# A change to a kernel

A Trainium2 kernel in Tile for eight cores. Each change is traced through the code before it is run; then its result is given, and at the end why.

## The inputs

From the reference program:

~~~python
kernel_name = 'mk_early_fusion_d1_tok_img1024_r4_8daf4b'
~~~

The reference program's inputs, by name, type and shape, before any split over the cores:

~~~text
x: bfloat16 [32, 3, 96, 96]
txt: bfloat16 [32, 32, 256]
L0_tok_ln1_g: bfloat16 [768]
L0_tok_ln1_b: bfloat16 [768]
L0_tok_W_proj: bfloat16 [768, 256]
L0_tok_b_proj: bfloat16 [256]
L0_tok_ln2_g: bfloat16 [256]
L0_tok_ln2_b: bfloat16 [256]
L0_tok_cls_token: bfloat16 [1, 1, 256]
L0_tok_pos_emb: bfloat16 [1, 37, 256]
L0_attn_q_w: bfloat16 [16, 64, 256]
L0_attn_q_b: bfloat16 [16, 1, 64]
L0_attn_k_w: bfloat16 [16, 64, 256]
L0_attn_k_b: bfloat16 [16, 1, 64]
L0_attn_v_w: bfloat16 [16, 64, 256]
L0_attn_v_b: bfloat16 [16, 1, 64]
L0_attn_l_w: bfloat16 [256, 1024]
L0_attn_l_b: bfloat16 [1, 256]
L0_ffn_w_g: bfloat16 [256, 8]
L0_ffn_c_fc: bfloat16 [8, 256, 1024]
L0_ffn_c_proj: bfloat16 [8, 1024, 256]
~~~

## The kernel

This version passes the check below.

~~~python
from contextlib import ExitStack
from concourse import bass, mybir
BF = mybir.dt.bfloat16
F32 = mybir.dt.float32
U32 = mybir.dt.uint32
ACT = mybir.ActivationFunctionType
ALU = mybir.AluOpType
AX = mybir.AxisListType
PSUM = bass.MemoryType.PSUM
D = 256
NI = 4
S = 69
H = 16
E = 8
C = 128
CAP = 690
EPS = 1e-5
GROUPS = [list(range(8))]
P = 128
T = 3
R = 92
def input_shard_spec():
    ax = ("core_a", "core_b", "hbm")
    return {"x": (ax, None, None, None), "txt": (ax, None, None)}
def kernel(tc, ins, outs):
    with ExitStack() as ctx:
        _body(tc, tc.nc, {k: t[:] for k, t in ins.items()}, outs[0][:], ctx)
def _body(tc, nc, ins, out, ctx):
    pid = nc.gpsimd.partition_id()
    cst = ctx.enter_context(tc.tile_pool(name="cst", bufs=1))
    wk = ctx.enter_context(tc.tile_pool(name="wk", bufs=3))
    ms = ctx.enter_context(ExitStack())
    pas = ctx.enter_context(ExitStack())
    pa = pas.enter_context(tc.tile_pool(name="pa", bufs=1))
    psA = ctx.enter_context(ExitStack())
    mm = psA.enter_context(tc.tile_pool(name="mm", bufs=3, space=PSUM))
    sgp = psA.enter_context(tc.tile_pool(name="sgp", bufs=2, space=PSUM))
    def pair(shape=(P, 2, 512), dt=F32):
        return mm.tile(list(shape), dt, name="pp", tag="pp")
    def bank(shape=(P, 512), dt=F32):
        return sgp.tile(list(shape), dt, name="sg", tag="sg")
    ms.enter_context(tc.manual_schedule())
    sync, act, vec, pool, pe_ = nc.sync, nc.scalar, nc.vector, nc.gpsimd, nc.tensor
    xv = ins["x"].rearrange("b c (h p) v -> c b h (p v)", p=16)
    xs = pa.tile([72, 1536], BF, name="xs")
    for c, eng in enumerate((sync, act, pool)):
        eng.dma_start(out=xs[c * 24:(c + 1) * 24, :], in_=xv[c])
    wp = pa.tile([P, 2, 3, D], BF, name="wp")
    sync.dma_start(out=wp[:], in_=ins["L0_tok_W_proj"].rearrange("(a q c) e -> q a (c e)", a=2, c=3))
    g1 = pa.tile([P, 2, 3], BF, name="g1")
    b1 = pa.tile([P, 2, 3], BF, name="b1")
    act.dma_start(out=g1[:], in_=ins["L0_tok_ln1_g"].rearrange("(a q c) -> q a c", a=2, c=3))
    act.dma_start(out=b1[:], in_=ins["L0_tok_ln1_b"].rearrange("(a q c) -> q a c", a=2, c=3))
    act.preload_act_table_set("natural_log_exp_and_others")
    ones = cst.tile([P, P], BF, name="ones")
    vec.memset(ones[:], 1.0)
    zr = cst.tile([P, 512], BF, name="zr")
    vec.memset(zr[:], 0.0)
    ident = cst.tile([P, P], BF, name="ident")
    pool.memset(ident[:], 1.0)
    pool.affine_select(out=ident[:], in_=ident[:], pattern=[[-1, P]], compare_op=ALU.is_equal, fill=0.0, base=0, channel_multiplier=1)
    def warm(n):
        ps = bank()
        for _ in range(n):
            pe_.matmul(ps[:], lhsT=ones[:], rhs=zr[:], start=True, stop=True)
    tr = pa.tile([66, 2, D], BF, name="tr")
    ta = pa.tile([66, 2, D], BF, name="ta")
    tv = ins["txt"].rearrange("(g a) j d -> a j g d", a=2)
    vec.memset(ta[:], 0.0)
    for a in range(2):
        sync.dma_start(out=tr[a * 33:a * 33 + 32], in_=tv[a])
        pool.dma_start(out=tr[a * 33 + 32:a * 33 + 33], in_=ins["L0_tok_cls_token"][0].unsqueeze(1).broadcast_to([1, 2, D]))
    for a in range(2):
        pool.dma_start(out=ta[a * 33 + 32:a * 33 + 33], in_=ins["L0_tok_pos_emb"][0, 0:1, :].unsqueeze(1).broadcast_to([1, 2, D]))
    pos = pa.tile([72, D], BF, name="pos")
    for a in range(2):
        pool.dma_start(out=pos[a * 36:(a + 1) * 36, :], in_=ins["L0_tok_pos_emb"][0, 1:37, :])
    def bload(name, src, p, n, eng):
        t = pa.tile([p, n], BF, name=name)
        eng.dma_start(out=t[:], in_=src.partition_broadcast(p))
        return t
    bp = pa.tile([1, D], BF, name="bp")
    act.dma_start(out=bp[:], in_=ins["L0_tok_b_proj"].unsqueeze(0))
    g2 = bload("g2", ins["L0_tok_ln2_g"], 72, D, act)
    b2 = bload("b2", ins["L0_tok_ln2_b"], 72, D, act)
    lb = bload("lb", ins["L0_attn_l_b"].rearrange("o d -> (o d)"), 72, D, sync)
    wqkv = []
    def wload(nm):
        t = pa.tile([P, 8, D], BF, name=f"w{nm}")
        sync.dma_start(out=t[:], in_=ins[f"L0_attn_{nm}_w"].rearrange("h p d -> (h p) d").rearrange("(m r) d -> r m d", r=P))
        wqkv.append(t)
    wload("q")
    wload("k")
    qb = pa.tile([P, 8], BF, name="qb")
    kb = pa.tile([P, 8], BF, name="kb")
    sync.dma_start(out=qb[:], in_=ins["L0_attn_q_b"].rearrange("(m a) o p -> (a o p) m", a=2))
    sync.dma_start(out=kb[:], in_=ins["L0_attn_k_b"].rearrange("(m a) o p -> (a o p) m", a=2))
    wload("v")
    vb = pa.tile([1, 1024], BF, name="vb")
    sync.dma_start(out=vb[:], in_=ins["L0_attn_v_b"].rearrange("h o p -> o (h p)"))
    wl = pa.tile([P, 2, 1024], BF, name="wl")
    sync.dma_start(out=wl[:], in_=ins["L0_attn_l_w"].rearrange("(a r) f -> r a f", r=P))
    wg = cst.tile([P, 2, E], BF, name="wg")
    sync.dma_start(out=wg[:], in_=ins["L0_ffn_w_g"].rearrange("(k p) e -> p k e", p=P))
    w1 = []
    w2 = []
    def eload(e):
        a = cst.tile([P, 2, 1024], BF, name=f"w1_{e}")
        b = cst.tile([P, 8, D], BF, name=f"w2_{e}")
        sync.dma_start(out=a[:], in_=ins["L0_ffn_c_fc"][e].rearrange("(k p) f -> p k f", p=P))
        sync.dma_start(out=b[:], in_=ins["L0_ffn_c_proj"][e].rearrange("(f p) d -> p f d", p=P))
        w1.append(a)
        w2.append(b)
    def rsqrt(dst, var, eps=EPS):
        act.activation(out=dst, in_=var, func=ACT.Ln, bias=eps)
        act.activation(out=dst, in_=dst, func=ACT.Exp, scale=-0.5)
    xT = pa.tile([P, 2, NI, 96], BF, name="xT")
    kT = pa.tile([P, 8, NI, 96], BF, name="kT")
    vec.memset(xT[:, :, :, S:96], 0.0)
    vec.memset(kT[:, :, :, S:96], 0.0)
    warm(7)
    xp = pa.tile([P, 2, 3, NI, 36], BF, name="xp")
    xq = pa.tile([P, 2, 3, NI, 36], BF, name="xq")
    xr = [pa.tile([72, 6, 8, 16], BF, name=f"xr{a}") for a in range(2)]
    wpg = pa.tile([P, 2, 3, D + 2], BF, name="wpg")
    g1f = pa.tile([P, 2, 3], F32, name="g1f")
    bb = pa.tile([P, 6, 72], BF, name="bb")
    pool.memset(wpg[:, :, :, D:D + 1], 1.0)
    pool.tensor_copy(out=g1f[:], in_=g1[:])
    pool.tensor_copy(out=bb[:], in_=b1[:].rearrange("p a c -> p (a c)").unsqueeze(2).broadcast_to([P, 6, 72]))
    def wscale(j, eng):
        a, c = divmod(j, 3)
        if eng is act:
            act.mul(out=wpg[:, a, c, 0:D], in_=wp[:, a, c, :], mul=g1f[:, a, c:c + 1])
        else:
            eng.tensor_scalar(out=wpg[:, a, c, 0:D], in0=wp[:, a, c, :], scalar1=g1f[:, a, c:c + 1], scalar2=None, op0=ALU.mult)
    psx = pair((P, 2, 1024), BF)
    for a in range(2):
        vec.tensor_copy(out=xr[a][:], in_=xs[:, a * 768:(a + 1) * 768].rearrange("p (y w q) -> p w y q", y=8, w=6))
        for w in range(6):
            pe_.transpose(psx[:, a, w * 72:(w + 1) * 72], xr[a][:, w].rearrange("p y q -> p (y q)"), ident[:72, :72])
    for a in range(2):
        pv = psx[:, a, 0:432].rearrange("p (w z h) -> p z h w", h=6, z=12)
        vec.tensor_copy(out=xp[:, a].rearrange("p c b (h w) -> p (c b) h w", w=6), in_=pv)
    for j, eng in enumerate((vec, vec, vec, vec, act, act)):
        wscale(j, eng)
    for a in range(2):
        act.activation(out=xq[:, a], in_=xp[:, a], func=ACT.Square)
    h = [pa.tile([72, D], F32, name=f"h{j}") for j in range(4)]
    st_ps = pair()
    z = pair()
    cols = lambda t, j, g: t[:, j // 3, j % 3, 2 * g:2 * g + 2, :].rearrange("p b s -> p (b s)")
    for j in range(6):
        pe_.matmul(st_ps[:72, 1, 0:D], lhsT=bb[:, j, :], rhs=wp[:, j // 3, j % 3, :], start=(j == 0), stop=False)
    pe_.matmul(st_ps[:72, 1, 0:D], lhsT=ones[0:1, :72], rhs=bp[:], start=False, stop=True)
    for j in range(6):
        pe_.matmul(st_ps[:72, 0, 0:D], lhsT=ones[:, :72], rhs=wpg[:, j // 3, j % 3, 0:D], start=(j == 0), stop=(j == 5))
    sT = pa.tile([72, 2, D], F32, name="sT")
    act.copy(out=sT[:], in_=st_ps[:72, :, 0:D])
    for g in range(2):
        for j in range(6):
            pe_.matmul(z[:72, g, 0:D + 1], lhsT=cols(xp, j, g), rhs=wpg[:, j // 3, j % 3, 0:D + 1], start=(j == 0), stop=(j == 5))
    sm = bank()
    for g in range(2):
        for j in range(6):
            pe_.matmul(sm[:72, g:g + 1], lhsT=cols(xq, j, g), rhs=ones[:, 0:1], start=(j == 0), stop=(j == 5))
    pb = pa.tile([72, D], F32, name="pb")
    ln = {}
    def stats(key, srcs):
        p, n = srcs[0].shape[0], len(srcs)
        st = wk.tile([R, n, 6], F32, name="st" + key)
        mv = wk.tile([R, n, 2], F32, name="mv" + key)
        rs = wk.tile([R, n], F32, name="rs" + key)
        for i, src in enumerate(srcs):
            vec.bn_stats(out=st[:p, i], in_=src)
        for i in range(n):
            vec.bn_aggr(out=mv[:p, i], in_=st[:p, i])
        rsqrt(rs[:p], mv[:p, :, 1])
        ln[key] = mv, rs
    def norm(key, i, src, dst):
        p = src.shape[0]
        mv, rs = ln[key]
        vec.tensor_scalar(out=dst, in0=src, scalar1=mv[:p, i, 0:1], scalar2=rs[:p, i:i + 1], op0=ALU.subtract, op1=ALU.mult)
    xh = {}
    def xhat(j, key):
        n = (72, 66)[j % 2]
        xh[j] = wk.tile([72, D], BF, name="xh", bufs=4)
        norm(key, j // 2, h[j][:n], xh[j][:n])
    def xtrans(kind):
        n = (72, 66)[kind]
        ps = bank((P, 2, 512), BF)
        for g in range(2):
            for k in range(2):
                pe_.transpose(ps[:, g, k * 72:k * 72 + n], xh[2 * g + kind][:n, k * P:(k + 1) * P], ident[:n, :n])
        for g in range(2):
            dst = xT[:, :, 2 * g:2 * g + 2, :]
            src = ps[:, g, 0:144].rearrange("p (k x) -> p k x", k=2)[:, :, 0:n].rearrange("p k (a b) -> p k a b", a=2)
            if kind == 0:
                vec.tensor_copy(out=dst[:, :, :, 1:37], in_=src)
            else:
                vec.tensor_copy(out=dst[:, :, :, 37:69], in_=src[:, :, :, 0:32])
                vec.tensor_copy(out=dst[:, :, :, 0:1], in_=src[:, :, :, 32:33])
    for g in range(2):
        pool.tensor_tensor(out=h[2 * g + 1][:66], in0=tr[:, g, :], in1=ta[:, g, :], op=ALU.add)
    pool.tensor_tensor(out=pb[:], in0=pos[:], in1=b2[:], op=ALU.add)
    stats("t", [h[1][:66], h[3][:66]])
    nm = wk.tile([72, 2], F32, name="nm")
    va = wk.tile([72, 2], F32, name="va")
    r1 = wk.tile([72, 2], F32, name="r1")
    vec.tensor_scalar(out=nm[:], in0=z[:72, :, D], scalar1=-1.0 / 768, scalar2=None, op0=ALU.mult)
    z1 = [wk.tile([72, D], F32, name=f"z1_{g}", bufs=1) for g in range(2)]
    zc = [wk.tile([72, D], F32, name=f"zc_{g}", bufs=1) for g in range(2)]
    vec.tensor_tensor(out=va[:], in0=nm[:], in1=nm[:], op=ALU.mult)
    vec.scalar_tensor_tensor(out=zc[0][:], in0=sT[:, 0, :], scalar=nm[:, 0:1], in1=z[:72, 0, 0:D], op0=ALU.mult, op1=ALU.add)
    vec.scalar_tensor_tensor(out=va[:], in0=sm[:72, 0:2], scalar=1.0 / 768, in1=va[:], op0=ALU.mult, op1=ALU.subtract)
    vec.scalar_tensor_tensor(out=zc[1][:], in0=sT[:, 0, :], scalar=nm[:, 1:2], in1=z[:72, 1, 0:D], op0=ALU.mult, op1=ALU.add)
    vec.tensor_scalar(out=va[:], in0=va[:], scalar1=0.0, scalar2=EPS, op0=ALU.max, op1=ALU.add)
    rsqrt(r1[:], va[:], 0.0)
    wT = [pa.tile([P, 2, 1024], BF, name=f"wT{i}") for i in range(3)]
    wps = {}
    def wtrans(i):
        wps[i] = pair((P, 2, 1024), BF)
        for k in range(2):
            for m in range(8):
                pe_.transpose(wps[i][:, k, m * P:(m + 1) * P], wqkv[i][:, m, k * P:(k + 1) * P], ident[:])
    def wevac(i, k, copy):
        copy(out=wT[i][:, k, :], in_=wps[i][:, k])
    wtrans(0)
    wtrans(1)
    wtrans(2)
    wevac(0, 0, act.copy)
    wevac(0, 1, act.copy)
    for g in range(2):
        vec.scalar_tensor_tensor(out=z1[g][:], in0=zc[g][:], scalar=r1[:, g:g + 1], in1=sT[:, 1, :], op0=ALU.mult, op1=ALU.add)
    stats("z", [z1[0][:], z1[1][:]])
    wevac(1, 0, act.copy)
    wevac(1, 1, act.copy)
    z2 = [wk.tile([72, D], F32, name=f"z2_{g}", bufs=1) for g in range(2)]
    for g in range(2):
        vec.scalar_tensor_tensor(out=z2[g][:], in0=z1[g][:], scalar=ln["z"][0][:72, g, 0:1], in1=g2[:], op0=ALU.subtract, op1=ALU.mult)
    for g in range(2):
        vec.scalar_tensor_tensor(out=h[2 * g][:], in0=z2[g][:], scalar=ln["z"][1][:72, g:g + 1], in1=pb[:], op0=ALU.mult, op1=ALU.add)
    stats("p", [h[0][:], h[2][:]])
    xhat(1, "t")
    xhat(3, "t")
    xhat(0, "p")
    xhat(2, "p")
    wevac(2, 0, act.copy)
    xtrans(1)
    xtrans(0)
    wevac(2, 1, vec.tensor_copy)
    hlc = cst.tile([R, T, D], F32, name="hlc")
    def put(src, row):
        n, o = src.shape[0], 0
        while o < n:
            t, p = divmod(row + o, R)
            c = min(n - o, R - p)
            sync.dma_start(out=hlc[p:p + c, t, :], in_=src[o:o + c])
            o += c
    eload(0)
    eload(1)
    for j in (1, 3, 0, 2):
        n = (72, 66)[j % 2]
        hl = pa.tile([72, D], F32, name=f"hl{j}")
        pool.tensor_tensor(out=hl[:n], in0=h[j][:n], in1=lb[:n], op=ALU.add)
        for a in range(2):
            row = (j // 2 * 2 + a) * S
            if j % 2 == 0:
                put(hl[a * 36:(a + 1) * 36], row + 1)
            else:
                put(hl[a * 33:a * 33 + 32], row + 37)
                put(hl[a * 33 + 32:a * 33 + 33], row)
    for e in range(2, E):
        eload(e)
    lT = pa.tile([P, 8, 2, P], BF, name="lT")
    qT = pa.tile([P, 8, NI, S], BF, name="qT")
    v = {}
    qb8 = pa.tile([P, 8], F32, name="qb8")
    kbf = pa.tile([P, 8], F32, name="kbf")
    pool.tensor_scalar(out=qb8[:], in0=qb[:], scalar1=0.125, scalar2=None, op0=ALU.mult)
    pool.tensor_copy(out=kbf[:], in_=kb[:])
    xTc = xT[:, :, :, 0:S]
    xTp = xT[:].rearrange("p k i s -> p k (i s)")
    def qk(m):
        ps = pair()
        for i in range(2):
            for k in range(2):
                pe_.matmul(ps[:, i, 0:NI * S], lhsT=wT[i][:, k, m * P:(m + 1) * P], rhs=xTc[:, k], start=(k == 0), stop=(k == 1))
        pv = ps[:, :, 0:NI * S].rearrange("p b (i s) -> p b i s", s=S)
        act.activation(out=qT[:, m], in_=pv[:, 0], func=ACT.Identity, bias=qb8[:, m:m + 1], scale=0.125)
        vec.tensor_scalar(out=kT[:, m, :, 0:S], in0=pv[:, 1], scalar1=kbf[:, m:m + 1], scalar2=None, op0=ALU.add)
    def vproj(t):
        for g in range(2):
            ps = bank()
            pe_.matmul(ps[:], lhsT=ones[0:1, :], rhs=vb[:, g * 512:(g + 1) * 512], start=True, stop=False)
            for k in range(2):
                pe_.matmul(ps[:], lhsT=xTp[:, k, t * P:(t + 1) * P], rhs=wT[2][:, k, g * 512:(g + 1) * 512], start=False, stop=(k == 1))
            for n, (i, p0, c) in enumerate(VPARTS[t]):
                v[t, i, g] = pa.tile([P, 512], BF, name=f"v{t}{i}{g}")
                if n == 0:
                    act.mul(out=v[t, i, g][:], in_=ps[:], mul=vmask[:, t, n:n + 1])
                else:
                    vec.tensor_scalar(out=v[t, i, g][:], in0=ps[:], scalar1=vmask[:, t, n:n + 1], scalar2=None, op0=ALU.mult)
    def ltrans():
        ps = pair((P, 2, 1024), BF)
        for k in range(2):
            for m in range(8):
                pe_.transpose(ps[:, k, m * P:(m + 1) * P], wl[:, k, m * P:(m + 1) * P], ident[:])
            act.copy(out=lT[:, :, k, :], in_=ps[:, k].rearrange("p (m r) -> p m r", m=8))
    PIECES = (((0, 0, 96, 0), (1, 0, 32, 96)),
              ((1, 32, 64, 0), (2, 0, 64, 64)),
              ((2, 64, 32, 0), (3, 0, 32, 32), (3, 32, 64, 64)))
    VPARTS = (((0, 0, 69), (1, 96, 32)), ((1, 0, 37), (2, 64, 64)), ((2, 0, 5), (3, 32, 69)))
    vmask = pa.tile([P, T, 2], F32, name="vmask")
    pool.memset(vmask[:], 1.0)
    for t in range(T):
        for n, (i, p0, c) in enumerate(VPARTS[t]):
            m = vmask[:, t, n:n + 1]
            if p0 > 0:
                pool.affine_select(out=m, in_=m, pattern=[[0, 1]], compare_op=ALU.is_ge, fill=0.0, base=-p0, channel_multiplier=1)
            if p0 + c < P:
                pool.affine_select(out=m, in_=m, pattern=[[0, 1]], compare_op=ALU.is_gt, fill=0.0, base=p0 + c, channel_multiplier=-1)
    cT = pa.tile([P, 8, NI * S], BF, name="cT")
    exs, en = {}, {}
    def scores(t, g):
        sp = pair()
        for a in range(4):
            m = g * 4 + a
            for (i, s0, n, p0) in PIECES[t]:
                for par in range(2):
                    r = slice(par * 64, par * 64 + 64)
                    pe_.matmul(sp[p0:p0 + n, par, a * S:(a + 1) * S], lhsT=kT[r, m, i, s0:s0 + n], rhs=qT[r, m, i, :], start=True, stop=True)
        spv = sp[:, :, 0:4 * S].rearrange("p b (a q) -> p b a q", q=S)
        mx = wk.tile([P, 2, 4], F32, name="mx")
        vec.tensor_reduce(out=mx[:], in_=spv, axis=AX.X, op=ALU.max)
        sd = wk.tile([P, 2, 4, S], F32, name="sd")
        vec.tensor_tensor(out=sd[:], in0=spv, in1=mx[:].unsqueeze(3).broadcast_to([P, 2, 4, S]), op=ALU.subtract)
        exs[t, g] = wk.tile([P, 2, 4, S], BF, name="ex", bufs=6)
        act.activation(out=exs[t, g][:], in_=sd[:], func=ACT.Exp)
    def sums(t, g):
        sm_ = wk.tile([P, 2, 4], F32, name="sum")
        vec.tensor_reduce(out=sm_[:], in_=exs[t, g][:], axis=AX.X, op=ALU.add)
        rc = wk.tile([P, 2, 4], F32, name="rc")
        vec.reciprocal(out=rc[:], in_=sm_[:])
        eng = vec if (t, g) == (0, 1) else pool
        en[t, g] = wk.tile([P, 2, 4, S], BF, name="en", bufs=6)
        eng.tensor_tensor(out=en[t, g][:], in0=exs[t, g][:], in1=rc[:].unsqueeze(3).broadcast_to([P, 2, 4, S]), op=ALU.mult)
    def context(i, g, copy):
        ts = [t for t in range(T) if (t, i, g) in v]
        cp = bank()
        for a in range(4):
            for t in ts:
                for par in range(2):
                    c = (2 * a + par) * 64
                    pe_.matmul(cp[par * 64:par * 64 + 64, a * S:(a + 1) * S], lhsT=v[t, i, g][:, c:c + 64], rhs=en[t, g][:, par, a, :], start=(t == ts[0]), stop=(t == ts[-1]))
        copy(out=cT[:, g * 4:(g + 1) * 4, i * S:(i + 1) * S], in_=cp[:, 0:4 * S].rearrange("p (a s) -> p a s", s=S))
    iot8 = cst.tile([R, E], F32, name="iot8")
    pool.iota(iot8[:], pattern=[[1, E]], base=0, channel_multiplier=0, allow_small_or_imprecise_dtypes=True)
    tri = cst.tile([R, R], BF, name="tri")
    trii = cst.tile([R, R], BF, name="trii")
    for t_, op_ in ((tri, ALU.is_gt), (trii, ALU.is_ge)):
        pool.memset(t_[:], 1.0)
        pool.affine_select(out=t_[:], in_=t_[:], pattern=[[1, R]], compare_op=op_, fill=0.0, base=0, channel_multiplier=-1)
    iot = cst.tile([R, C], BF, name="iot")
    pool.iota(iot[:], pattern=[[1, C]], base=1, channel_multiplier=0, allow_small_or_imprecise_dtypes=True)
    rm_all = cst.tile([R, 8, 8], F32, name="rm_all")
    pool.memset(rm_all[:], 1.0)
    pool.affine_select(out=rm_all[:], in_=rm_all[:], pattern=[[1, 8], [-1, 8]], compare_op=ALU.is_gt, fill=0.0, base=0, channel_multiplier=0)
    rmask = cst.tile([R, 8], F32, name="rmask")
    pool.tensor_copy(out=rmask[:], in_=rm_all[:, bass.ds(pid, 1), :].rearrange("p a b -> p (a b)"))
    h2 = cst.tile([R, T, D], F32, name="h2")
    x2 = cst.tile([R, T, D], BF, name="x2")
    top = cst.tile([R, T, 8], F32, name="top")
    tix = cst.tile([R, T, 8], U32, name="tix")
    mkb = cst.tile([R, T, 3, E], BF, name="mkb")
    def post1(lo, hi):
        op = pair()
        for t in range(lo, hi):
            for m in range(8):
                pe_.matmul(op[:R, t - lo, 0:D], lhsT=cT[:, m, t * R:(t + 1) * R], rhs=lT[:, m, :, :].rearrange("p a b -> p (a b)"), start=(m == 0), stop=(m == 7))
        for t in range(lo, hi):
            vec.tensor_tensor(out=h2[:, t], in0=op[:R, t - lo, 0:D], in1=hlc[:, t, :], op=ALU.add)
        stats(f"f{lo}", [h2[:, t] for t in range(lo, hi)])
    def post2(lo, hi):
        ps = pair((P, 2, 1024), BF)
        x2T = wk.tile([P, 2, 2, R], BF, name="x2T")
        lp = pair()
        lg = wk.tile([R, 2, E], F32, name="lg")
        for t in range(lo, hi):
            norm(f"f{lo}", t - lo, h2[:, t], x2[:, t])
            for k in range(2):
                pe_.transpose(ps[:, t - lo, k * R:(k + 1) * R], x2[:, t, k * P:(k + 1) * P], ident[:R, :R])
            act.copy(out=x2T[:, t - lo].rearrange("p k r -> p (k r)"), in_=ps[:, t - lo, 0:2 * R])
            for k in range(2):
                pe_.matmul(lp[:R, t - lo, 0:E], lhsT=x2T[:, t - lo, k, :], rhs=wg[:, k, :], start=(k == 0), stop=(k == 1))
        for t in range(lo, hi):
            vec.tensor_copy(out=lg[:, t - lo], in_=lp[:R, t - lo, 0:E])
            vec.max_with_indices(out_max=top[:, t], out_indices=tix[:, t], in_=lg[:, t - lo])
        n = hi - lo
        vec.tensor_tensor(out=mkb[:, lo:hi, 0:2, :], in0=iot8[:].unsqueeze(1).unsqueeze(1).broadcast_to([R, n, 2, E]), in1=tix[:, lo:hi, 0:2].unsqueeze(3).broadcast_to([R, n, 2, E]), op=ALU.is_equal)
        vec.tensor_tensor(out=mkb[:, lo:hi, 2, :], in0=mkb[:, lo:hi, 0, :], in1=mkb[:, lo:hi, 1, :], op=ALU.add)
    for m in range(4):
        qk(m)
    scores(2, 0)
    for m in range(4, 8):
        qk(m)
    scores(2, 1)
    vproj(2)
    sums(2, 0)
    scores(1, 0)
    vproj(1)
    sums(2, 1)
    scores(1, 1)
    sums(1, 0)
    context(3, 0, act.copy)
    vproj(0)
    scores(0, 0)
    sums(1, 1)
    context(3, 1, act.copy)
    context(2, 0, act.copy)
    scores(0, 1)
    ltrans()
    sums(0, 0)
    context(2, 1, act.copy)
    post1(2, 3)
    sums(0, 1)
    context(1, 0, act.copy)
    context(0, 0, act.copy)
    context(1, 1, act.copy)
    context(0, 1, vec.tensor_copy)
    post2(2, 3)
    post1(0, 2)
    post2(0, 2)
    sl = cst.tile([R, T, E], F32, name="sl")
    rks = cst.tile([R, T, 2, E], F32, name="rks")
    cn = pair()
    for b in range(T):
        pe_.matmul(cn[:, 0, 0:2 * E], lhsT=ones[:R, :P], rhs=mkb[:, b, 0:2, :].rearrange("p a e -> p (a e)"), start=(b == 0), stop=(b == T - 1))
    cnt = cst.tile([P, 2 * E], F32, name="cnt")
    act.copy(out=cnt[:], in_=cn[:, 0, 0:2 * E])
    every = cst.tile([P, 8, 2 * E], F32, name="every")
    with tc.collective(replica_groups=GROUPS, shared_outs=[every[:]], sems=1) as cc:
        (recv,) = cc.sems
        inc = cc.remote_dma_broadcast_einops(every[:], cnt[:], remote_sem=recv, repeat="R p f -> S p R f")
        cc.wait_inc(recv, inc, acquire=[every[:]])
    rkp = pair()
    rk = rkp[:R, 0, 0:T * 3 * E].rearrange("p (t a e) -> p t a e", t=T, a=3)
    for (lo, hi, tr_) in ((2, 3, trii), (0, 2, tri)):
        for t in range(T):
            for b in range(t + 1):
                pe_.matmul(rk[:, t, lo:hi, :].rearrange("p a e -> p (a e)"), lhsT=(tr_[:] if b == t else ones[:R, :R]), rhs=mkb[:, b, lo:hi, :].rearrange("p a e -> p (a e)"), start=(b == 0), stop=(b == t))
    vec.tensor_tensor(out=sl[:], in0=rk[:, :, 2, :], in1=mkb[:, :, 2, :], op=ALU.mult)
    ms.close()
    p2 = cst.tile([R, T, 2], F32, name="p2")
    pe = cst.tile([R, T], F32, name="pe")
    vec.tensor_tensor(out=pe[:], in0=top[:, :, 1], in1=top[:, :, 0], op=ALU.subtract)
    act.activation(out=pe[:], in_=pe[:], func=ACT.Exp)
    vec.tensor_scalar(out=p2[:, :, 1], in0=pe[:], scalar1=1.0, scalar2=None, op0=ALU.add)
    vec.reciprocal(out=p2[:, :, 0], in_=p2[:, :, 1])
    vec.tensor_tensor(out=p2[:, :, 1], in0=p2[:, :, 0], in1=pe[:], op=ALU.mult)
    vec.tensor_copy(out=rks[:], in_=rk[:, :, 0:2, :])
    psA.close()
    pas.close()
    ep = ctx.enter_context(tc.tile_pool(name="ep", bufs=3, reuse_waits="tile"))
    hp = ctx.enter_context(tc.tile_pool(name="hp", bufs=3, space=PSUM))
    yp = ctx.enter_context(tc.tile_pool(name="yp", bufs=3, space=PSUM))
    ap = ctx.enter_context(tc.tile_pool(name="ap", bufs=1, space=PSUM))
    acc = [ap.tile([R, 2, D], F32, name="acc0"), ap.tile([R, 1, D], F32, name="acc1")]
    pts, xsel, cws, hss, ws8 = {}, {}, {}, {}, cst.tile([C, E], F32, name="ws8")
    def dispatch(e):
        pt = ep.tile([R, T, C], BF, name="pt")
        for t in range(T):
            nc.vector.tensor_scalar(out=pt[:, t, :], in0=iot[:], scalar1=sl[:, t, e:e + 1], scalar2=None, op0=ALU.is_equal)
        dp = yp.tile([P, 2, C], F32, name="yps", tag="yps")
        for k in range(2):
            for t in range(T):
                nc.tensor.matmul(dp[:, k, :], lhsT=x2[:, t, k * P:(k + 1) * P], rhs=pt[:, t, :], start=(t == 0), stop=(t == T - 1))
        xsel[e] = ep.tile([P, 2, C], BF, name="xsel")
        nc.vector.tensor_copy(out=xsel[e][:], in_=dp[:])
        pts[e] = pt
    def transp(e):
        tp = yp.tile([C, T, R], BF, name="yps", tag="yps")
        for t in range(T):
            nc.tensor.transpose(tp[:, t, :], pts[e][:, t, :], ident[:R, :R])
        cws[e] = ep.tile([C, T, R], BF, name="cw")
        nc.vector.tensor_copy(out=cws[e][:], in_=tp[:])
    def up(e):
        hs = ep.tile([P, 8, C], BF, name="hs")
        for q in range(2):
            hps = hp.tile([P, 4, C], F32, name="hps")
            for f in range(4):
                for k in range(2):
                    nc.tensor.matmul(hps[:, f, :], lhsT=w1[e][:, k, (q * 4 + f) * P:(q * 4 + f + 1) * P], rhs=xsel[e][:, k, :], start=(k == 0), stop=(k == 1))
            nc.scalar.activation(out=hs[:, q * 4:q * 4 + 4, :], in_=hps[:], func=ACT.Gelu)
        hss[e] = hs
    def down(e):
        wsp = yp.tile([C, 1], F32, name="yps", tag="yps")
        for t in range(T):
            nc.tensor.matmul(wsp[:], lhsT=pts[e][:, t, :], rhs=wte[:, t, e:e + 1], start=(t == 0), stop=(t == T - 1))
        nc.vector.tensor_copy(out=ws8[:, e:e + 1], in_=wsp[:])
        yps = yp.tile([C, D], F32, name="yps", tag="yps")
        for f in range(8):
            nc.tensor.matmul(yps[:], lhsT=hss[e][:, f, :], rhs=w2[e][:, f, :], start=(f == 0), stop=(f == 7))
        y = ep.tile([C, D], BF, name="y")
        nc.vector.tensor_scalar(out=y[:], in0=yps[:], scalar1=ws8[:, e:e + 1], scalar2=None, op0=ALU.mult)
        for t in range(T):
            nc.tensor.matmul(acc[t // 2][:, t % 2, :], lhsT=cws[e][:, t, :], rhs=y[:], start=False, stop=(e == E - 1 and t > 0))
    dispatch(0)
    dispatch(1)
    nc.tensor.matmul(acc[0][:].rearrange("p a d -> p (a d)"), lhsT=ones[0:1, :R], rhs=zr[0:1, :], start=True, stop=False)
    nc.tensor.matmul(acc[1][:, 0, :], lhsT=ones[0:1, :R], rhs=zr[0:1, 0:D], start=True, stop=False)
    up(0)
    evw = cst.tile([R, 8, 2 * E], F32, name="evw")
    nc.vector.tensor_tensor(out=evw[:], in0=every[:R], in1=rmask[:].unsqueeze(2).broadcast_to([R, 8, 2 * E]), op=ALU.mult)
    off = cst.tile([R, 2, E], F32, name="off")
    nc.vector.tensor_reduce(out=off[:].rearrange("p a e -> p (a e)"), in_=evw[:].rearrange("p r f -> p f r"), axis=AX.X, op=ALU.add)
    tot = cst.tile([R, E], F32, name="tot")
    nc.vector.tensor_reduce(out=tot[:], in_=every[:R, :, 0:E].rearrange("p r f -> p f r"), axis=AX.X, op=ALU.add)
    nc.vector.tensor_tensor(out=off[:, 1, :], in0=off[:, 1, :], in1=tot[:], op=ALU.add)
    wt = cst.tile([R, T, 2, E], F32, name="wt")
    nc.vector.tensor_tensor(out=wt[:], in0=rks[:], in1=off[:].unsqueeze(1).broadcast_to([R, T, 2, E]), op=ALU.add)
    nc.vector.tensor_scalar(out=wt[:], in0=wt[:], scalar1=float(CAP), scalar2=None, op0=ALU.is_lt)
    for t in range(T):
        nc.vector.tensor_tensor(out=wt[:, t], in0=wt[:, t], in1=mkb[:, t, 0:2, :], op=ALU.mult)
    nc.vector.tensor_tensor(out=wt[:], in0=wt[:], in1=p2[:].unsqueeze(3).broadcast_to([R, T, 2, E]), op=ALU.mult)
    wte = cst.tile([R, T, E], BF, name="wte")
    nc.vector.tensor_tensor(out=wte[:], in0=wt[:, :, 0, :], in1=wt[:, :, 1, :], op=ALU.add)
    transp(0)
    for e in range(E):
        if e + 2 < E:
            dispatch(e + 2)
        if e + 1 < E:
            up(e + 1)
            transp(e + 1)
        down(e)
    fin = cst.tile([R, T, D], BF, name="fin")
    for t in range(T):
        nc.vector.tensor_tensor(out=fin[:, t, :], in0=acc[t // 2][:, t % 2, :], in1=h2[:, t], op=ALU.add)
    gat = ep.tile([R, 8, T * D], BF, name="gat", bufs=1)
    with tc.collective(replica_groups=GROUPS, shared_outs=[gat[:]], sems=1) as cc:
        (recv,) = cc.sems
        inc = cc.remote_dma_broadcast_einops(gat[:], fin[:].rearrange("p i d -> p (i d)"), remote_sem=recv, repeat="R p f -> S p R f")
        cc.wait_inc(recv, inc, acquire=[gat[:]])
    ov = out.rearrange("b s d -> (b s) d").rearrange("(r t p) d -> p r t d", r=8, p=R)
    gv = gat[:].rearrange("p r (t d) -> p r t d", d=D)
    for q, eng in enumerate((nc.sync, nc.scalar)):
        eng.dma_start(out=ov[:, 4 * q:4 * q + 4].rearrange("p r t d -> p (r t) d"), in_=gv[:, 4 * q:4 * q + 4].rearrange("p r t d -> p (r t) d"))
~~~

## The check

Each version is built for the chip and then run in the instruction-level simulator with its race detector on. The run must end, and the outputs must be finite and agree with the reference within bounds. A version can fail by a data race, a semaphore race, a deadlock, NaN or inf, wrong values, a read of memory that it has not written, or a refusal by the build. The simulator fills memory that was never written with NaN and refuses most reads of bytes that still belong to an earlier tile. Tile gives a tile its slot at its first write; tiles of one tag take their slots in the order in which the code first writes them, while other ready work may be reordered; a deadlock over slots is found when the kernel is built. The race detector takes semaphore waits and drains, with what follows from them, as order. Queue order serves between TensorE's matmuls and transposes, except in the row-tile case below; on another engine it does not order a compute instruction's write after an earlier compute instruction's read, whatever the distance. It also counts as data races, when nothing orders them, two engines on one PSUM bank and 32-partition quadrant, reads included; two matmuls from different row tiles of one tiling mode into one bank and quadrant; and two Pool instructions in which different Q7 cores both read or both write the same 16 partitions, the cores being counted from each operand's start partition. A wait on an engine's compute instruction covers its earlier compute instructions. Most reads of SBUF or PSUM bytes last written under another tensor's name are refused, padding included.

## Change 1, to the kernel above

~~~diff
--- before.py
+++ after.py
@@ -228,6 +228,7 @@
     wtrans(0)
     wtrans(1)
     wtrans(2)
+    warm(9)
     wevac(0, 0, act.copy)
     wevac(0, 1, act.copy)
     for g in range(2):
@@ -248,6 +249,7 @@
     wevac(2, 0, act.copy)
     xtrans(1)
     xtrans(0)
+    warm(2)
     wevac(2, 1, vec.tensor_copy)
     hlc = cst.tile([R, T, D], F32, name="hlc")
     def put(src, row):
@@ -274,7 +276,7 @@
         eload(e)
     lT = pa.tile([P, 8, 2, P], BF, name="lT")
     qT = pa.tile([P, 8, NI, S], BF, name="qT")
-    v = {}
+    v, vz = {}, {}
     qb8 = pa.tile([P, 8], F32, name="qb8")
     kbf = pa.tile([P, 8], F32, name="kbf")
     pool.tensor_scalar(out=qb8[:], in0=qb[:], scalar1=0.125, scalar2=None, op0=ALU.mult)
@@ -289,37 +291,34 @@
         pv = ps[:, :, 0:NI * S].rearrange("p b (i s) -> p b i s", s=S)
         act.activation(out=qT[:, m], in_=pv[:, 0], func=ACT.Identity, bias=qb8[:, m:m + 1], scale=0.125)
         vec.tensor_scalar(out=kT[:, m, :, 0:S], in0=pv[:, 1], scalar1=kbf[:, m:m + 1], scalar2=None, op0=ALU.add)
+    PIECES = (((0, 0, 96, 0), (1, 0, 32, 96)),
+              ((1, 32, 64, 0), (2, 0, 64, 64)),
+              ((2, 64, 32, 0), (3, 0, 32, 32), (3, 32, 64, 64)))
+    VPARTS = (((0, 0, 69), (1, 96, 32)), ((1, 0, 37), (2, 64, 64)), ((2, 0, 5), (3, 32, 69)))
+    for t in range(T):
+        for i, p0, c in VPARTS[t]:
+            if (t, i) != (0, 0):
+                vz[t, i] = pa.tile([P, 1024], BF, name=f"vz{t}{i}")
+                pool.memset(vz[t, i][:], 0.0)
     def vproj(t):
+        v[t] = pa.tile([P, 1024], BF, name=f"v{t}")
         for g in range(2):
             ps = bank()
             pe_.matmul(ps[:], lhsT=ones[0:1, :], rhs=vb[:, g * 512:(g + 1) * 512], start=True, stop=False)
             for k in range(2):
                 pe_.matmul(ps[:], lhsT=xTp[:, k, t * P:(t + 1) * P], rhs=wT[2][:, k, g * 512:(g + 1) * 512], start=False, stop=(k == 1))
-            for n, (i, p0, c) in enumerate(VPARTS[t]):
-                v[t, i, g] = pa.tile([P, 512], BF, name=f"v{t}{i}{g}")
-                if n == 0:
-                    act.mul(out=v[t, i, g][:], in_=ps[:], mul=vmask[:, t, n:n + 1])
-                else:
-                    vec.tensor_scalar(out=v[t, i, g][:], in0=ps[:], scalar1=vmask[:, t, n:n + 1], scalar2=None, op0=ALU.mult)
+            act.copy(out=v[t][:, g * 512:(g + 1) * 512], in_=ps[:])
+    def vcopy(t, g):
+        for i, p0, c in VPARTS[t]:
+            if (t, i) != (0, 0):
+                for o, n in (((32, 32), (64, 37)) if p0 == 32 else ((p0, c),)):
+                    pool.tensor_copy(out=vz[t, i][o:o + n, g * 512:(g + 1) * 512], in_=v[t][o:o + n, g * 512:(g + 1) * 512])
     def ltrans():
         ps = pair((P, 2, 1024), BF)
         for k in range(2):
             for m in range(8):
                 pe_.transpose(ps[:, k, m * P:(m + 1) * P], wl[:, k, m * P:(m + 1) * P], ident[:])
             act.copy(out=lT[:, :, k, :], in_=ps[:, k].rearrange("p (m r) -> p m r", m=8))
-    PIECES = (((0, 0, 96, 0), (1, 0, 32, 96)),
-              ((1, 32, 64, 0), (2, 0, 64, 64)),
-              ((2, 64, 32, 0), (3, 0, 32, 32), (3, 32, 64, 64)))
-    VPARTS = (((0, 0, 69), (1, 96, 32)), ((1, 0, 37), (2, 64, 64)), ((2, 0, 5), (3, 32, 69)))
-    vmask = pa.tile([P, T, 2], F32, name="vmask")
-    pool.memset(vmask[:], 1.0)
-    for t in range(T):
-        for n, (i, p0, c) in enumerate(VPARTS[t]):
-            m = vmask[:, t, n:n + 1]
-            if p0 > 0:
-                pool.affine_select(out=m, in_=m, pattern=[[0, 1]], compare_op=ALU.is_ge, fill=0.0, base=-p0, channel_multiplier=1)
-            if p0 + c < P:
-                pool.affine_select(out=m, in_=m, pattern=[[0, 1]], compare_op=ALU.is_gt, fill=0.0, base=p0 + c, channel_multiplier=-1)
     cT = pa.tile([P, 8, NI * S], BF, name="cT")
     exs, en = {}, {}
     def scores(t, g):
@@ -333,7 +332,7 @@
         spv = sp[:, :, 0:4 * S].rearrange("p b (a q) -> p b a q", q=S)
         mx = wk.tile([P, 2, 4], F32, name="mx")
         vec.tensor_reduce(out=mx[:], in_=spv, axis=AX.X, op=ALU.max)
-        sd = wk.tile([P, 2, 4, S], F32, name="sd")
+        sd = wk.tile([P, 2, 4, S], F32, name="sd", bufs=2)
         vec.tensor_tensor(out=sd[:], in0=spv, in1=mx[:].unsqueeze(3).broadcast_to([P, 2, 4, S]), op=ALU.subtract)
         exs[t, g] = wk.tile([P, 2, 4, S], BF, name="ex", bufs=6)
         act.activation(out=exs[t, g][:], in_=sd[:], func=ACT.Exp)
@@ -346,13 +345,14 @@
         en[t, g] = wk.tile([P, 2, 4, S], BF, name="en", bufs=6)
         eng.tensor_tensor(out=en[t, g][:], in0=exs[t, g][:], in1=rc[:].unsqueeze(3).broadcast_to([P, 2, 4, S]), op=ALU.mult)
     def context(i, g, copy):
-        ts = [t for t in range(T) if (t, i, g) in v]
+        ts = [t for t in range(T) if i in [q[0] for q in VPARTS[t]]]
         cp = bank()
         for a in range(4):
             for t in ts:
                 for par in range(2):
                     c = (2 * a + par) * 64
-                    pe_.matmul(cp[par * 64:par * 64 + 64, a * S:(a + 1) * S], lhsT=v[t, i, g][:, c:c + 64], rhs=en[t, g][:, par, a, :], start=(t == ts[0]), stop=(t == ts[-1]))
+                    src, n = (v[t], S) if (t, i) == (0, 0) else (vz[t, i], P)
+                    pe_.matmul(cp[par * 64:par * 64 + 64, a * S:(a + 1) * S], lhsT=src[:n, g * 512 + c:g * 512 + c + 64], rhs=en[t, g][:n, par, a, :], start=(t == ts[0]), stop=(t == ts[-1]))
         copy(out=cT[:, g * 4:(g + 1) * 4, i * S:(i + 1) * S], in_=cp[:, 0:4 * S].rearrange("p (a s) -> p a s", s=S))
     iot8 = cst.tile([R, E], F32, name="iot8")
     pool.iota(iot8[:], pattern=[[1, E]], base=0, channel_multiplier=0, allow_small_or_imprecise_dtypes=True)
@@ -373,11 +373,11 @@
     top = cst.tile([R, T, 8], F32, name="top")
     tix = cst.tile([R, T, 8], U32, name="tix")
     mkb = cst.tile([R, T, 3, E], BF, name="mkb")
-    def post1(lo, hi):
-        op = pair()
+    def proj(lo, hi, op, g):
         for t in range(lo, hi):
-            for m in range(8):
+            for m in range(g * 4, g * 4 + 4):
                 pe_.matmul(op[:R, t - lo, 0:D], lhsT=cT[:, m, t * R:(t + 1) * R], rhs=lT[:, m, :, :].rearrange("p a b -> p (a b)"), start=(m == 0), stop=(m == 7))
+    def post1(lo, hi, op):
         for t in range(lo, hi):
             vec.tensor_tensor(out=h2[:, t], in0=op[:R, t - lo, 0:D], in1=hlc[:, t, :], op=ALU.add)
         stats(f"f{lo}", [h2[:, t] for t in range(lo, hi)])
@@ -402,34 +402,46 @@
     for m in range(4):
         qk(m)
     scores(2, 0)
+    scores(1, 0)
     for m in range(4, 8):
         qk(m)
+    sums(2, 0)
+    sums(1, 0)
+    vproj(2)
+    vcopy(2, 0)
+    vproj(1)
+    vcopy(1, 0)
     scores(2, 1)
-    vproj(2)
-    sums(2, 0)
-    scores(1, 0)
-    vproj(1)
+    vcopy(2, 1)
+    vcopy(1, 1)
+    scores(1, 1)
     sums(2, 1)
-    scores(1, 1)
-    sums(1, 0)
+    vproj(0)
+    vcopy(0, 0)
+    vcopy(0, 1)
     context(3, 0, act.copy)
-    vproj(0)
     scores(0, 0)
     sums(1, 1)
+    context(2, 0, act.copy)
     context(3, 1, act.copy)
-    context(2, 0, act.copy)
     scores(0, 1)
     ltrans()
     sums(0, 0)
     context(2, 1, act.copy)
-    post1(2, 3)
+    op2 = pair()
+    proj(2, 3, op2, 0)
+    proj(2, 3, op2, 1)
     sums(0, 1)
+    post1(2, 3, op2)
     context(1, 0, act.copy)
     context(0, 0, act.copy)
+    op0 = pair()
+    proj(0, 2, op0, 0)
     context(1, 1, act.copy)
     context(0, 1, vec.tensor_copy)
+    proj(0, 2, op0, 1)
     post2(2, 3)
-    post1(0, 2)
+    post1(0, 2, op0)
     post2(0, 2)
     sl = cst.tile([R, T, E], F32, name="sl")
     rks = cst.tile([R, T, 2, E], F32, name="rks")
~~~

### Trace

1. Hunks, in order.
   - `warm(9)` and `warm(2)` each add one `sgp` bank tile (tag `sg`, 2 slots) with matmuls of `ones` by `zr`.
   - `vz = {}` is added.
   - `PIECES` and `VPARTS` move up. Five `vz[t, i]` tiles [128,1024] BF in `pa` are zeroed by Pool.
   - `vproj` writes `v[t]` [128,1024] with one ACT copy per g. New `vcopy` copies rows of `v[t]` into `vz` on Pool. The twelve old masked tiles and `vmask` go.
   - `sd` goes from 3 to 2 slots.
   - `context` reads `v[0]` (69 rows) or `vz` (128 rows).
   - `post1` splits into `proj` (half of m each) and `post1`, with `op2` and `op0` of tag `pp` (3 slots of 2 banks).
   - The calls are reordered.

2. Is there space? Sizes are per partition, rounded to 32 B.
   - `cst`: w1 and w2 65536, hlc and h2 6144, x2 and fin 3072, zr 1024, remainder 3680, total 79456.
   - `wk`: stats 1824, xh 2048, nm/va/r1 288, z1/zc/z2 6144, mx/sum/rc 288, sd 2×2208 = 4416, ex and en 2×6×1120 = 13440, x2T 2208, lg 192, total 30848.
   - `pa`: three raw and three transposed weights 24576, v and vz 8×2048 = 16384, kT 6144, qT 4416, cT 4416, lT and wl 8192, h and hl 8192, xs and wp 6144, xp and xq 3456, xr 3072, wpg 3104, vb and sT 4096, xT 1536, tr and ta 2048, pos/bp/g2/b2/lb 2560, pb 1024, bb 864, small tiles 224, total 100448.
   - The sum is 210752 against 208 KiB = 212992, so 2240 B remain. The previous version sums to 208896. It fits, unless an unseen reserve exceeds 2240 B.

3. Do the `sg` slots lock? First writes run warm(7), `sm`, warm(9), xtrans(1), xtrans(0), warm(2). Warm(9) takes the slot of warm(7), which has no reader. Xtrans(1) takes the slot of `sm`, read by VectorE before that point. Warm(2) takes xtrans(1)'s slot, freed by VectorE copies already issued. No wait points forward.

4. Do the `pp` slots lock? `op2` is read by `post1(2, 3, op2)` before `op0` begins. During `post2(2, 3)` the live tiles are `op0`, `ps` and `lp`, three for three slots. `post1(0, 2, op0)` then frees `op0`, and the last `post2` takes slots whose readers have already been issued. The two-slot `sd` makes the third `scores` wait for the first Exp, issued earlier on ACT. This closes.

5. Is `proj` fed? For `proj(2, 3, op2, ·)` the columns are 184..275, images 2 and 3. `context(3,0)`, `(2,0)`, `(3,1)` and `(2,1)` all precede it. For `proj(0, 2, op0, 0)` the columns are 0..183, images 0 to 2, with m 0..3. `context(2,0)`, `(1,0)` and `(0,0)` precede it. The second half follows `context(1,1)` and `context(0,1)`. Each t has its own bank, and nothing else starts a group there between the halves, so the `start=(m == 0)` bits survive. lT comes from `ltrans()` earlier.

6. Are the values right? Padded token 96·i + s gives t0 rows 0..68 for image 0 and 96..127 for image 1. t1 has rows 0..36 for image 1 and 64..127 for image 2. t2 has rows 0..4 for image 2 and 32..100 for image 3. These equal `VPARTS`. The split (32,32),(64,37) covers 32..100. All other `vz` rows are 0 from the memset. `en` is written on all 128 partitions, since `PIECES` fills each sp and kT's padding is zero. For (0,0), `src[:69]` by `en[:69]` contracts only image 0. Nothing reads unwritten bytes.

7. Order between engines: each `vcopy` reads `v[t]` after the ACT copy, and context reads `vz` after Pool. These are data dependencies that Tile tracks. Every context matmul starts at partition 0 with more than 64 rows, so no second row tile meets in `cp`.

8. What are the new Pool instructions' neighbours? Earlier Pool compute operands all start at partition 0: `h[2 * g + 1][:66]`, `hl[:n]`, `bb[:]`, the affine selects. There core k always meets partitions 16k to 16k+15. The new `vz[t, i][o:o + n, ...]` has o = 0, 96, 64, 32. The check counts cores from each operand's start partition. With o = 32, core 0 reads and writes 32..47 and core 1 takes 48..63. With o = 64, core 0 takes 64..79. With o = 96, core 0 takes 96..111.

9. Can those meet another core on the same partitions? In program order Pool runs the multiply of `sums(2, 0)`, the multiply of `sums(1, 0)`, then `vcopy(2, 0)`. The multiply into `en[1, 0][:]` spans 128 partitions from 0, so core 2 reads `exs` and writes `en` on 32..47. `vcopy(2, 0)` then issues its piece at 32, where core 0 reads `v[2]` and writes `vz[2, 3]` on 32..47. The check's rule names the same 16 partitions, reads included, so it concerns partitions rather than common bytes.

10. Is there a wait between them? The piece at 32 depends on ACT's copy into `v[2]` and on the memset of `vz[2, 3]`. The memset precedes both multiplies, so waiting for it says nothing about the multiply. ACT's copy depends on matmuls of xT, wT and vb, not on `en[1, 0]`. The first reader of `en[1, 0]` is `context(2, 0)`, much later. Tile tracks dependencies through tile accesses, and these two share no tile. The Trainium skill's GPSIMD page says consecutive Pool instructions are no barrier between Q7 cores: a core starts the next instruction as soon as its own share is done. So nothing printed orders the pair.

11. Other pairs: `vcopy(1, 0)` writes `vz[1, 1][0:37]`, with core 2 on 32..36, after `vcopy(2, 0)` used core 0 on 32..47. They touch different tiles, and the wait on ACT's copy into `v[1]` does not order them, since that copy does not depend on `vcopy(2, 0)`. `vcopy(0, ·)` at 96 uses core 0, against core 2 for the [64:128] piece of `vz[1, 2]`. The same conflict recurs several times. The memset against the copy of one `vz` tile is a tracked write after write, so that pair is ordered.

12. Weighing: space, slots, values and PSUM close. What remains is Pool copies starting at 32, 64 and 96 beside full-height Pool multiplies with no wait between them. This is present on every schedule, because the schedule is manual. The one doubt is whether the builder inserts a Pool self-wait for such pairs, which no printed line shows. The forecast is a data race, met first near `vcopy(2, 0)`.

Verdict before the run: it fails with a data race (chance of passing: 27 in 100).

### Result

The version passed the check.

## Why change 1 passed

A near version was refused by the build:

~~~text
ValueError: Not enough space for pool "pa" with 98.09375 kb per partition, max_allocated=0 in MemoryType.SB. There was 97.96875 kb per partition left
Pool allocated at kernel.py:43
~~~

From that version to this one:

~~~diff
--- before.py
+++ after.py
@@ -333,5 +333,5 @@
         mx = wk.tile([P, 2, 4], F32, name="mx")
         vec.tensor_reduce(out=mx[:], in_=spv, axis=AX.X, op=ALU.max)
-        sd = wk.tile([P, 2, 4, S], F32, name="sd")
+        sd = wk.tile([P, 2, 4, S], F32, name="sd", bufs=2)
         vec.tensor_tensor(out=sd[:], in0=spv, in1=mx[:].unsqueeze(3).broadcast_to([P, 2, 4, S]), op=ALU.subtract)
         exs[t, g] = wk.tile([P, 2, 4, S], BF, name="ex", bufs=6)
~~~

The tightest place is SBUF space, and `sd = wk.tile([P, 2, 4, S], F32, name="sd", bufs=2)` keeps it. The near version differs only in leaving `sd` at the default three slots of `wk`. Its message says `pa` needs 98.09375 KiB (100448 B) with 97.96875 KiB (100320 B) left, so it is 128 B short. One `sd` slot is 2·4·69·4 = 2208 B. Dropping it leaves 102528 B, 2080 B more than `pa` needs. The growth comes from three `v` and five `vz` tiles, 16384 B, in place of twelve masked tiles and `vmask`, 12320 B.

Two slots do not lock: each `scores` issues the Exp that reads its `sd`, so the third use waits only for the first Exp.

The deciding rule is that each pool must fit in what the earlier pools leave, and it comes from the message.

The Pool copies at partitions 32, 64 and 96 rewrite bytes of the `pool.memset(vz[t, i][:], 0.0)` under a different core numbering, but both accesses name the same tile, so Tile orders them. The multiply of `sums(1, 0)` touches `exs` and `en`, which share no bytes with `v[2]` or `vz[2, 3]`; what kept that pair from being reported is not shown.

On a chip. No chip run of this version is shown, and a pass in the simulator leaves that open.

The trace in hindsight. The forecast went wrong in step 12. Steps 8 and 9 count the cores as the check does, and the check's sentence does name the same 16 partitions. Step 10 showed only that "nothing printed orders the pair"; step 12 turned that into "with no wait between them", which nothing shown supports, and gave too little weight to the doubt that it named itself, a Pool wait added by the build. The pass shows only that no such pair was reported. Whether the build orders such pairs, or the detector asks for more than shared partitions, such as shared bytes, is not shown. The pair that does share bytes, memset and copy, was closed rightly in step 11. Step 12's "present on every schedule" rests on the same missing wait: a manual schedule fixes the order of the instructions but does not show which waits the build adds.

Step 2's total for `pa`, 100448 B, matches the message exactly. Its spare of 2240 B is 160 B too high: the message implies 2080 B, and the printed text does not place the difference.

To carry over. When a change adds Pool copies at partition starts other than 0, look for pairs in which different cores meet on the same 16 partitions and ask what orders them; that no wait is printed does not show that the build adds none. When tiles grow in a nearly full SBUF, sum the pools in bytes, since one `sd` slot decided this build.
